# A change to a kernel

A Trainium2 kernel in Tile for eight cores. Each change is traced through the code before it is run; then its result is given, and at the end why.

## The inputs

From the reference program:

~~~python
kernel_name = 'mk_seq_preln_d1_jaxref_r8_a20de1'
~~~

The reference program's inputs, by name, type and shape, before any split over the cores:

~~~text
L0_attn_x: bfloat16 [8, 512, 128]
L0_attn_Wq: bfloat16 [128, 128]
L0_attn_bq: bfloat16 [128]
L0_attn_Wk: bfloat16 [128, 128]
L0_attn_bk: bfloat16 [128]
L0_attn_Wv: bfloat16 [128, 128]
L0_attn_bv: bfloat16 [128]
L0_attn_Wo: bfloat16 [128, 128]
L0_attn_bo: bfloat16 [128]
L0_ffn_Wqkv: bfloat16 [6, 128, 3072]
L0_ffn_q_scale: bfloat16 [6, 64]
L0_ffn_k_scale: bfloat16 [6, 64]
L0_ffn_Wo: bfloat16 [6, 1024, 128]
L0_ffn_ln_g: bfloat16 [6, 128]
L0_ffn_ln_b: bfloat16 [6, 128]
L0_ffn_W1: bfloat16 [6, 128, 682]
L0_ffn_b1: bfloat16 [6, 682]
L0_ffn_W2: bfloat16 [6, 341, 128]
L0_ffn_b2: bfloat16 [6, 128]
~~~

## The kernel

This version passes the check below.

~~~python
import numpy as np
import ml_dtypes
import concourse.bass as bass
import concourse.tile as tile
from concourse import mybir
BF = mybir.dt.bfloat16
F32 = mybir.dt.float32
AF = mybir.ActivationFunctionType
ALU = mybir.AluOpType
PSUM = bass.MemoryType.PSUM
DEPTH = 6
S = 512
C = 256
NC = S // C
CAP, FLOOR = 60.0, -69.0
def input_shard_spec():
    return {"L0_attn_x": (("core_a", "core_b", "hbm"), None, None)}
def _rotations():
    half = np.arange(0, 64, 2, dtype=np.float64)
    freq = 1.0 / 10000.0 ** (half / 64)
    base = (half + 0.4 * 64) / (1.4 * 64)
    def mat(p, sign):
        c, s = np.cos(p * freq), np.sin(p * freq)
        z = base ** (sign * p / 16.0)
        m = np.zeros((64, 64))
        i = np.arange(32)
        m[i, i] = c * z
        m[i + 32, i] = -s * z
        m[i + 32, i + 32] = c * z
        m[i, i + 32] = s * z
        out = np.zeros((128, 128))
        out[:64, :64] = m
        out[64:, 64:] = m
        return out
    mats = [mat(p, 1) for p in range(64)] + [mat(p, -1) for p in range(64)] + [mat(p, -1) for p in range(-32, 0)]
    return np.concatenate(mats, axis=1)
def _consts():
    p = np.arange(128)
    ident = np.eye(128)
    center = np.eye(128) - 1.0 / 128
    mean = np.full((128, 128), 1.0 / 128)
    j = p % 64
    i = np.arange(32)
    keep = np.where(j[:, None] < 32, i[None, :] <= j[:, None], i[None, :] >= j[:, None] - 32)
    cap, masked = (v / (8.0 * 65536.0) for v in (CAP, FLOOR))
    m64 = np.tile(np.where(keep, cap, masked), (1, 2))
    first = m64.copy()
    first[0:32, 0:32] = masked
    sel = np.zeros((128, 2, 32))
    exp_ = np.zeros((128, 2, 128))
    for b in range(2):
        for a in range(2):
            sel[64 * a:64 * a + 64, b, 2 * b + a] = 1.0
            for g in range(4):
                exp_[32 * g + 2 * b + a, b, 64 * a:64 * a + 64] = 1.0
    parts = dict(ident=ident, center=center, mean=mean, m64=m64, first=first, sel=sel.reshape(128, 64), exp_=exp_.reshape(128, 256))
    offs, o = {}, 0
    for k, v in parts.items():
        offs[k] = (o, o + v.shape[1])
        o += v.shape[1]
    return np.concatenate(list(parts.values()), axis=1), offs
def kernel(tc, ins, outs):
    nc = tc.nc
    out = outs[0]
    cnp, coff = _consts()
    const_d = nc.inline_tensor(cnp.astype(ml_dtypes.bfloat16), name="const_blob")
    rot_d = nc.inline_tensor(_rotations().astype(ml_dtypes.bfloat16), name="rot_blob")
    SYNC = mybir.DependencyInfo(mybir.DependencyClass.Sync, mybir.DependencyReason.DATA)
    NOSYNC = mybir.DependencyInfo(mybir.DependencyClass.NoSync, mybir.DependencyReason.DATA)
    from contextlib import ExitStack
    with ExitStack() as es:
        pool = lambda name, bufs, **k: es.enter_context(tc.tile_pool(name=name, bufs=bufs, **k))
        cp = pool("cp", 1)
        wp = pool("wp", 2)
        ap_ = pool("ap", 1)
        ps = pool("ps", 1, space=PSUM)
        dp = pool("dp", 1, space=bass.MemoryType.DRAM)
        def psum(c, dt=F32, shape=(128, 512)):
            return ps.tile(list(shape), dt, tag="g%d" % c, name="g%d" % c, bufs=4)
        def act(c, shape, dt, name, bufs=1):
            return ap_.tile(list(shape), dt, tag="%s_%d" % (name, c), name="%s_%d" % (name, c), bufs=bufs)
        def acc(out, lhsT, rhs, start, stop):
            return nc.tensor.matmul(out, lhsT, rhs, start=start, stop=stop, skip_group_check=True)
        def mm(out, lhsT, rhs):
            return nc.tensor.matmul(out, lhsT, rhs, start=True, stop=True)
        table = [None, None]
        def ln_exp_table(c, after=None):
            p = nc.scalar.preload_act_table_set("natural_log_exp_and_others")
            if after is not None:
                tc.add_manual_dep(p.ins, after.ins.name, NOSYNC, reason="table")
            table[c] = p
        def act_fn(c, *a, **k):
            f = nc.scalar.activation(*a, **k)
            if table[c] is not None:
                tc.add_manual_dep(f.ins, table[c].ins.name, NOSYNC, reason="table")
                table[c] = None
            return f
        x_tok = cp.tile([128, 4, 128], BF, name="x_tok")
        nc.sync.dma_start(out=x_tok[:], in_=ins["L0_attn_x"][0].rearrange("(n p) d -> p n d", p=128))
        cb = cp.tile([128, cnp.shape[1]], BF, name="cb")
        nc.scalar.dma_start(out=cb[:], in_=const_d[:])
        K = {k: cb[:, a:b] for k, (a, b) in coff.items()}
        wraw = cp.tile([128, 2, 128], BF, name="wraw")
        nc.sync.dma_start(out=wraw[:, 0, :], in_=ins["L0_attn_Wq"][:, :])
        nc.scalar.dma_start(out=wraw[:, 1, :], in_=ins["L0_attn_Wk"][:, :])
        NV = 13
        vt = cp.tile([6, NV, 128], BF, name="vt")
        vt0 = cp.tile([4, 4, 128], BF, name="vt0")
        nc.gpsimd.memset(vt0[:], 0.0)
        nc.gpsimd.memset(vt[:], 0.0)
        wq0 = cp.tile([128, 2, 4, 4, 32], BF, name="wq0")
        nc.gpsimd.memset(wq0[:], 0.0)
        v0 = cp.tile([128, 4, 16, 32], BF, name="v0")
        nc.gpsimd.memset(v0[:, 0:2], 0.0)
        nc.gpsimd.memset(v0[:, 0:2, :, 8:9], 1.0)
        with nc.allow_non_contiguous_dma(reason="small vectors"):
            nc.sync.dma_start(out=vt0[0:4, 0, :].rearrange("s (g d) -> s g d", g=4)[:, :, 0:8],
                              in_=ins["L0_attn_bq"][:].rearrange("(s g d) -> s g d", s=4, g=4))
            nc.scalar.dma_start(out=vt0[0:4, 1, :].rearrange("s (g d) -> s g d", g=4)[:, :, 0:8],
                                in_=ins["L0_attn_bk"][:].rearrange("(s g d) -> s g d", s=4, g=4))
            nc.sync.dma_start(out=vt0[0:1, 2, :], in_=ins["L0_attn_bv"][:].rearrange("(o d) -> o d", o=1))
            nc.scalar.dma_start(out=vt0[0:1, 3, :], in_=ins["L0_attn_bo"][:].rearrange("(o d) -> o d", o=1))
        w0 = cp.tile([128, 2, 128], BF, name="w0")
        nc.sync.dma_start(out=w0[:, 0, :], in_=ins["L0_attn_Wv"][:, :])
        nc.scalar.dma_start(out=w0[:, 1, :], in_=ins["L0_attn_Wo"][:, :])
        for i in range(2):
            nc.vector.tensor_copy(out=wq0[:, i, :, :, 0:8],
                                  in_=wraw[:, i, :].rearrange("p (s g d) -> p s g d", s=4, g=4))
        cols = []
        for half in range(2):
            for jj, n in enumerate((114, 114, 113)):
                cols.append((341 * half + 114 * jj, n))
        loads = []
        for r in range(2):
            loads.append((vt[0:6, 0, 64 * r:64 * r + 64], ins["L0_ffn_q_scale"][:, :]))
            loads.append((vt[0:6, 1, 64 * r:64 * r + 64], ins["L0_ffn_k_scale"][:, :]))
        loads.append((vt[0:6, 2, :], ins["L0_ffn_ln_g"][:, :]))
        loads.append((vt[0:6, 3, :], ins["L0_ffn_ln_b"][:, :]))
        loads.append((vt[0:6, 4, :], ins["L0_ffn_b2"][:, :]))
        for jj, (o, n) in enumerate(cols):
            loads.append((vt[0:6, 5 + jj, 0:n], ins["L0_ffn_b1"][:, o:o + n]))
        with nc.allow_non_contiguous_dma(reason="small vectors"):
            for i, (o, s) in enumerate(loads):
                nc.sync.dma_start(out=o, in_=s)
        qsr = cp.tile([128, 2, 6, 64], BF, name="qsr")
        for i, n in enumerate(("q", "k")):
            src = ins["L0_ffn_%s_scale" % n][:, :].rearrange("(o l) d -> o l d", o=1).to_broadcast([128, 6, 64])
            nc.sync.dma_start(out=qsr[:, i], in_=src)
        def load_layer(l):
            W = {}
            W["qkv"] = wp.tile([128, 3072], BF, name="wqkv")
            nc.sync.dma_start(out=W["qkv"][:], in_=ins["L0_ffn_Wqkv"][l])
            W["o"] = wp.tile([128, 8, 128], BF, name="wo")
            nc.sync.dma_start(out=W["o"][:], in_=ins["L0_ffn_Wo"][l].rearrange("(h p) f -> p h f", p=128))
            W["1"] = wp.tile([128, 682], BF, name="w1")
            nc.sync.dma_start(out=W["1"][:], in_=ins["L0_ffn_W1"][l])
            W["2"] = wp.tile([114, 3, 128], BF, name="w2")
            nc.sync.dma_start(out=W["2"][:, 0:2, :], in_=ins["L0_ffn_W2"][l, 0:228].rearrange("(j p) f -> p j f", j=2))
            nc.sync.dma_start(out=W["2"][0:113, 2, :], in_=ins["L0_ffn_W2"][l, 228:341])
            return W
        Ws = {0: load_layer(0)}
        rot = cp.tile([128, 160, 128], BF, name="rot")
        for b in (0, 2, 1, 3):
            nc.sync.dma_start(out=rot[:, 40 * b:40 * b + 40, :],
                              in_=rot_d[:, 5120 * b:5120 * b + 5120].rearrange("p (n d) -> p n d", d=128))
        clampb = cp.tile([128, 2], F32, name="clampb")
        nc.vector.memset(clampb[:, 0:1], -65536e-24)
        nc.vector.memset(clampb[:, 1:2], 65536e-24)
        epsb = cp.tile([128, 1], F32, name="epsb")
        nc.vector.memset(epsb[:], 1e-5)
        V0 = cp.tile([128, 4, 4], F32, name="V0")
        pt = psum(0, BF, (128, 4, 4))
        for b in range(4):
            nc.tensor.transpose(pt[:, b, :], vt0[0:4, b, :], K["ident"][0:4, 0:4])
        nc.vector.tensor_copy(out=V0[:], in_=pt[:])
        def prepare():
            V = cp.tile([128, NV, 6], F32, name="V")
            pt = psum(1, BF, (128, NV, 6))
            for b in range(11):
                nc.tensor.transpose(pt[:, b, :], vt[0:6, b, :], K["ident"][0:6, 0:6])
            nc.vector.tensor_copy(out=V[:, 0:11], in_=pt[:, 0:11])
            Vb = cp.tile([128, 6], BF, name="Vb")
            nc.vector.tensor_copy(out=Vb[:], in_=V[:, 3])
            def away_from_zero(src, shape, dt, nm):
                ab = cp.tile(shape, dt, name=nm + "a")
                res = cp.tile(shape, dt, name=nm)
                nc.vector.tensor_scalar(out=ab[:], in0=src, scalar1=-1.0, scalar2=None, op0=ALU.mult)
                nc.vector.tensor_tensor(out=ab[:], in0=ab[:], in1=src, op=ALU.max)
                nc.vector.tensor_scalar(out=ab[:], in0=ab[:], scalar1=1e-12, scalar2=1e-12, op0=ALU.is_lt, op1=ALU.mult)
                nc.vector.tensor_tensor(out=res[:], in0=ab[:], in1=src, op=ALU.add)
                return res
            qs = away_from_zero(V[:, 0:2], [128, 2, 6], F32, "qs")
            qr = away_from_zero(qsr[:], [128, 2, 6, 64], BF, "qr")
            wn = cp.tile([128, 2, 6], F32, name="wn")
            nc.vector.tensor_tensor(out=wn[:], in0=qs[:], in1=qs[:], op=ALU.mult)
            nc.vector.reciprocal(wn[:], wn[:])
            return V, Vb, qr, wn
        def prepare_layer(l, W):
            V, Vb, qr, wn = vecs
            pb = psum(1)
            for j in range(6):
                o, n = cols[j]
                mm(pb[0:n, j:j + 1], W["1"][:, o:o + n], Vb[:, l:l + 1])
            W["b1"] = wp.tile([128, 6], F32, name="b1p")
            pbv = pb[:, 0:6].rearrange("p (h j) -> p h j", h=2)
            bv = W["b1"][:].rearrange("p (h j) -> p h j", h=2)
            vv = V[:, 5:11, l].rearrange("p (h j) -> p h j", h=2)
            nc.vector.tensor_tensor(out=bv[0:114, :, 0:2], in0=pbv[0:114, :, 0:2], in1=vv[0:114, :, 0:2], op=ALU.add)
            nc.vector.tensor_tensor(out=bv[0:113, :, 2:3], in0=pbv[0:113, :, 2:3], in1=vv[0:113, :, 2:3], op=ALU.add)
            for i in range(2):
                for b in range(4):
                    o = 1024 * i + 256 * b
                    w = W["qkv"][:, o:o + 256].rearrange("p (h d) -> p h d", h=4)
                    nc.gpsimd.tensor_tensor(out=w, in0=w, in1=qr[:, i, l, None, :].to_broadcast([128, 4, 64]),
                                            op=ALU.mult)
            W["sel"] = wp.tile([128, 2, 64], BF, name="sel")
            for i in range(2):
                nc.vector.tensor_scalar(out=W["sel"][:, i], in0=K["sel"], scalar1=wn[:, i, l:l + 1], scalar2=None,
                                        op0=ALU.mult)
            return W
        bo0 = cp.tile([128, 1], F32, name="bo0")
        bvb = cp.tile([128, 1], BF, name="bvb")
        nc.vector.tensor_copy(out=bvb[:], in_=V0[:, 2, 0:1])
        pb = psum(0)
        mm(pb[:, 0:1], w0[:, 1, :], bvb[:])
        nc.vector.tensor_tensor(out=bo0[:], in0=pb[:, 0:1], in1=V0[:, 3, 0:1], op=ALU.add)
        kks = [cp.tile([128, 8, 4, 96], BF, name="kk%d" % i) for i in range(NC)]
        VO = [cp.tile([128, 16, 65], BF, name="vo%d" % t) for t in range(4)]
        VE = [cp.tile([128, 16, 65], BF, name="ve%d" % t) for t in range(4)]
        VE2 = cp.tile([128, 16, 65], BF, name="ve2b")
        qk0 = act(1, [128, 2, 4, S], BF, "qk")
        q0, k0 = qk0[:, 0], qk0[:, 1]
        rd_all = cp.tile([128, DEPTH, 2, 4, 8], F32, name="rd_all")
        rd0_all = cp.tile([128, NC, 4, 2, 4], F32, name="rd0_all")
        x1 = [cp.tile([128, C], F32, name="x1_%d" % c) for c in range(NC)]
        def init_buffers():
            nc.gpsimd.memset(v0[:, 2:4], 0.0)
            nc.gpsimd.memset(v0[:, 2:4, :, 8:9], 1.0)
            nc.gpsimd.memset(kks[0][:, :, 0, 0:32], 0.0)
            nc.gpsimd.memset(VE[0][0:32], 0.0)
            for t in range(4):
                nc.gpsimd.memset(VO[t][:, :, 64:65], 1.0)
        def normalized(c, xs, res, g=None):
            pm = psum(c)
            mm(pm[:, 0:C], K["center"], xs)
            sq = act(c, [128, C], BF, "ln_sq")
            nc.scalar.activation(out=sq[:], in_=pm[:, 0:C], func=AF.Square)
            pv = psum(c)
            mm(pv[:, 0:C], K["mean"], sq[:])
            lv = act(c, [128, C], F32, "ln_lv")
            act_fn(c, out=lv[:], in_=pv[:, 0:C], func=AF.Ln, bias=epsb[:])
            nc.scalar.activation(out=lv[:], in_=lv[:], func=AF.Exp, scale=-0.5)
            if g is None:
                nc.vector.tensor_tensor(out=res, in0=pm[:, 0:C], in1=lv[:], op=ALU.mult)
            else:
                nc.vector.scalar_tensor_tensor(out=res, in0=pm[:, 0:C], scalar=g, in1=lv[:],
                                               op0=ALU.mult, op1=ALU.mult)
        def shifted(c, h, hprev, name):
            xs = act(c, [128, C], BF, name)
            nc.gpsimd.tensor_copy(out=xs[0:64, :], in_=h[0:64, :])
            nc.gpsimd.tensor_copy(out=xs[64:128, 1:C], in_=h[64:128, 0:C - 1])
            if hprev is None:
                nc.gpsimd.memset(xs[64:128, 0:1], 0.0)
            else:
                nc.gpsimd.tensor_copy(out=xs[64:128, 0:1], in_=hprev[64:128, C - 1:C])
            return xs
        def residual(c):
            return act(c, [128, C], F32, "h", bufs=4)
        def clamp(s):
            nc.vector.tensor_scalar(out=s, in0=s, scalar1=CAP * 8.0 ** 0.5, scalar2=FLOOR * 8.0 ** 0.5,
                                    op0=ALU.min, op1=ALU.max)
        def attn0(c):
            ptr = psum(c, BF, (128, C))
            for t in range(2):
                nc.tensor.transpose(ptr[:, 128 * t:128 * t + 128], x_tok[:, 2 * c + t, :], K["ident"])
            xT = act(c, [128, C], BF, "xsA")
            nc.vector.tensor_copy(out=xT[:], in_=ptr[:])
            xn = act(c, [128, C], BF, "xnF")
            normalized(c, xT[:], xn[:])
            tok = slice(C * c, C * c + C)
            pv = psum(c)
            for t in range(2):
                mm(pv[:, 128 * t:128 * t + 128], xn[:, 128 * t:128 * t + 128], w0[:, 0, :])
            nc.vector.tensor_copy(out=v0[:, 2 * c:2 * c + 2, :, 0:8],
                                  in_=pv[:, 0:256].rearrange("p (t h d) -> p t h d", t=2, h=16))
            on = act(c, [128, 2, 16, 8], BF, "gl", bufs=3)
            for s in range(4):
                pq = psum(c)
                for i in range(2):
                    mm(pq[:, C * i:C * i + C], wq0[:, i, s].rearrange("p g d -> p (g d)"), xn[:])
                for i, dst in enumerate((q0, k0)):
                    nc.vector.tensor_scalar(out=dst[:, s, tok], in0=pq[:, C * i:C * i + C],
                                            scalar1=V0[:, i, s:s + 1], scalar2=None, op0=ALU.add)
                P = [[] for _ in range(4)]
                for g2 in range(0, 4, 2):
                    if c == 1:
                        sps = [psum(c) for _ in range(2)]
                        for kt in range(2):
                            for b in range(2):
                                r = slice(32 * (g2 + b), 32 * (g2 + b) + 32)
                                mm(sps[b][:, C * kt:C * kt + C], k0[r, s, 128 * kt:128 * kt + 128], q0[r, s, tok])
                        for b in range(2):
                            clamp(sps[b][:])
                            p = act(c, [128, 512], BF, "p", bufs=4 + 4 * c)
                            nc.scalar.activation(out=p[:], in_=sps[b][:], func=AF.Exp, scale=8.0 ** -0.5)
                            P[g2 + b] += [p[:, C * kt:C * kt + C] for kt in range(2)]
                    sps = [psum(c) for _ in range(2)]
                    for kt, q in ((2 * c, 0), (2 * c + 1, 128)):
                        for b in range(2):
                            r = slice(32 * (g2 + b), 32 * (g2 + b) + 32)
                            o = sps[b][:, 0:256] if q == 0 else sps[b][:, 256:384]
                            mm(o, k0[r, s, 128 * kt:128 * kt + 128], q0[r, s, C * c + q:C * c + C])
                    for b in range(2):
                        clamp(sps[b][:, 0:384])
                        p = act(c, [128, 384], BF, "p", bufs=4 + 4 * c)
                        nc.scalar.activation(out=p[:], in_=sps[b][:, 0:384], func=AF.Exp, scale=8.0 ** -0.5)
                        P[g2 + b] += [p[:, 0:256], p[:, 256:384]]
                        d = p[:, 0:384].rearrange("p (b t) -> p b t", b=3)[:, 0:3:2]
                        nc.gpsimd.affine_select(out=d, in_=d, pattern=[[0, 2], [1, 128]], base=0, channel_multiplier=-1,
                                                compare_op=ALU.is_ge, fill=0.0)
                po = psum(c)
                n = len(P[0])
                for kt in range(n):
                    for g in range(4):
                        qs_ = slice(128, 256) if kt == n - 1 else slice(0, 256)
                        acc(po[32 * g:32 * g + 32, qs_], v0[:, kt, 4 * s + g, :], P[g][kt], kt == 0, kt == n - 1)
                oS = act(c, [128, C], BF, "on", bufs=4)
                nc.vector.tensor_copy(out=oS[:], in_=po[:, 0:C])
                pf = psum(c, BF, (128, C))
                for t in range(2):
                    nc.tensor.transpose(pf[:, 128 * t:128 * t + 128], oS[:, 128 * t:128 * t + 128], K["ident"])
                o = pf[:, 0:256].rearrange("p (t g d) -> p t g d", t=2, g=4)
                rd = rd0_all[:, c, s]
                nc.vector.reciprocal(rd, o[:, :, :, 8])
                nc.vector.tensor_tensor(out=on[:, :, 4 * s:4 * s + 4, :], in0=o[:, :, :, 0:8],
                                        in1=rd[:, :, :, None].to_broadcast([128, 2, 4, 8]), op=ALU.mult)
            ptr = psum(c, BF, (128, C))
            for t in range(2):
                nc.tensor.transpose(ptr[:, 128 * t:128 * t + 128], on[:, t].rearrange("p h d -> p (h d)"), K["ident"])
            oT = act(c, [128, C], BF, "m", bufs=3)
            nc.vector.tensor_copy(out=oT[:], in_=ptr[:])
            py = psum(c)
            mm(py[:, 0:C], w0[:, 1, :], oT[:])
            nc.vector.scalar_tensor_tensor(out=x1[c][:], in0=py[:, 0:C], scalar=bo0[:], in1=xT[:], op0=ALU.add, op1=ALU.add)
            x1b = act(c, [128, C], BF, "xsF")
            nc.vector.tensor_copy(out=x1b[:], in_=x1[c][:])
            h = residual(c)
            normalized(c, x1b[:], h[:])
            return h
        xalt = {}
        def attn(l, c, W, h, hprev):
            xs = shifted(c, h, hprev, "xsA")
            kk = kks[c]
            VEl = [VE[0], VE[1], (VE[2], VE2)[l % 2], VE[3]]
            qk = act(c, [128, 2, 8, C], BF, "qk")
            sq = [act(c, [128, 8, C], BF, "w"), act(c, [128, 8, C], BF, "u")]
            rb = act(c, [128, 2, 8, C], BF, "rb")
            flat = lambda t: t.rearrange("p h t -> p (h t)")
            def project(i, hp2):
                h2 = slice(2 * hp2, 2 * hp2 + 2)
                pq = psum(c)
                for b in range(2):
                    f = 1024 * i + 128 * (2 * hp2 + b)
                    mm(pq[:, C * b:C * b + C], W["qkv"][:, f:f + 128], xs[:])
                act_fn(c, out=flat(qk[:, i, h2]), in_=pq[:], func=AF.Copy)
                e = nc.vector if i == 1 or hp2 > 1 else nc.gpsimd
                e.tensor_tensor(out=flat(sq[i][:, h2]), in0=flat(qk[:, i, h2]), in1=flat(qk[:, i, h2]), op=ALU.mult)
            def norms(i):
                pn = psum(c)
                for b in range(2):
                    for g in range(4):
                        acc(pn[32 * g:32 * g + 32, 0:C], W["sel"][:, i, 32 * b:32 * b + 32], sq[i][:, 2 * g + b, :],
                            b == 0, b == 1)
                for _ in range(5):
                    mm(pn[:, C:2 * C], K["ident"], sq[i][:, 0, :])
                n2 = act(c, [128, C], F32, "n2", bufs=2)
                act_fn(c, out=n2[:], in_=pn[:, 0:C], func=AF.Relu, scale=65536.0, bias=clampb[:, 0:1])
                act_fn(c, out=n2[:], in_=n2[:], func=AF.Ln, bias=clampb[:, 1:2])
                r = act(c, [128, C], BF, "r", bufs=2)
                act_fn(c, out=r[:], in_=n2[:], func=AF.Exp, scale=-0.5)
                return r
            def broadcast(i, r, gs):
                prs = {g: psum(c) for g in gs}
                for b in range(2):
                    for g in gs:
                        rg = slice(32 * g, 32 * g + 32)
                        mm(prs[g][:, C * b:C * b + C], K["exp_"][rg, 128 * b:128 * b + 128], r[rg, :])
                for g in gs:
                    act_fn(c, out=flat(rb[:, i, 2 * g:2 * g + 2]), in_=prs[g][:], func=AF.Copy)
            qv = qk[:].rearrange("p i h (m t) -> p i h m t", m=4)
            rv = rb[:].rearrange("p i h (m t) -> p i h m t", m=4)
            def rotate(i, base, t0, dsts, nm=4):
                pr = psum(c, shape=(128, 16, 8, 4))
                for n in range(16):
                    mm(pr[:, n, :, 0:nm], rot[:, base + n, :], qv[:, i, :, 0:nm, t0 + n])
                for m0, m1, dst in dsts:
                    nc.vector.tensor_tensor(out=dst.rearrange("p h m n -> p n h m"), in0=pr[:, :, :, m0:m1],
                                            in1=rv[:, i, :, m0:m1, t0:t0 + 16].rearrange("p h m n -> p n h m"),
                                            op=ALU.mult)
            def values():
                for t in range(2):
                    T = 2 * c + t
                    for hh in range(2):
                        pv = psum(c)
                        mm(pv[:], xs[:, 128 * t:128 * t + 128], W["qkv"][:, 2048 + 512 * hh:2560 + 512 * hh])
                        act_fn(c, out=VO[T][:, 8 * hh:8 * hh + 8, 0:64],
                               in_=pv[:].rearrange("p (h d) -> p h d", h=8), func=AF.Copy)
                    nc.sync.dma_start(out=VEl[T][32:128], in_=VO[T][0:96])
                    if T == 1:
                        nc.sync.dma_start(out=(VE[2], VE2)[l % 2][0:32], in_=VO[1][96:128])
                    if T in (0, 2):
                        nc.sync.dma_start(out=VEl[T + 1][0:32], in_=VO[T][96:128])
            def scores(G):
                sps = [psum(c, shape=(128, 2, 4, 2, 32)) for _ in range(2)]
                for t in range(2):
                    for hp in range(4):
                        for e in range(2):
                            for mq in range(2):
                                for a in range(2):
                                    ra = slice(64 * a, 64 * a + 64)
                                    m = 2 * t + mq
                                    mm(sps[a][64 * mq:64 * mq + 64, t, hp, e, :],
                                       kk[ra, 4 * G + hp, m, 32 * e:32 * e + 64],
                                       qq[ra, 4 * G + hp, m, 32 * e:32 * e + 32])
                for a in range(2):
                    v = sps[a][:].rearrange("p t h e q -> p t h (e q)")
                    for t, k in ((slice(0, 1), "first"), (slice(1, 2), "m64")) if c == 0 else ((slice(0, 2), "m64"),):
                        n = 4 * (t.stop - t.start)
                        o = v[:, t].rearrange("p t h x -> p (t h) x")
                        nc.vector.tensor_tensor(out=o, in0=o, in1=K[k][:, None, :].to_broadcast([128, n, 64]), op=ALU.min)
                P = []
                for a in range(2):
                    p = act(c, [128, 2, 4, 2, 32], BF, "p", bufs=4 + 4 * c)
                    act_fn(c, out=p[:], in_=sps[a][:], func=AF.Exp, scale=8.0 * 65536.0)
                    P.append(p)
                return P
            def combine(G, t, P):
                T = 2 * c + t
                ons = []
                for mq in range(2):
                    rm = slice(64 * mq, 64 * mq + 64)
                    po = psum(c)
                    o = po[:, 0:260].rearrange("p (h d) -> p h d", h=4)
                    for h2 in range(2):
                        for a in range(2):
                            for hs in range(2):
                                for e in range(2):
                                    hp = 2 * hs + h2
                                    r0 = 32 * (2 * hs + e)
                                    mm(o[r0:r0 + 32, 2 * h2 + a, :], P[a][rm, t, hp, e, :],
                                       (VEl, VO)[e][T][rm, 2 * (4 * G + hp) + a, :])
                    on = act(c, [128, 4, 64], BF, "on", bufs=4)
                    rd = rd_all[:, l, c, 2 * t + mq, 4 * G:4 * G + 4]
                    nc.vector.reciprocal(rd, o[:, :, 64])
                    nc.vector.tensor_tensor(out=on[:], in0=o[:, :, 0:64],
                                            in1=rd[:, :, None].to_broadcast([128, 4, 64]), op=ALU.mult)
                    ons.append(on)
                return ons
            def collect(G, t, ons):
                ptr = psum(c, BF, (128, 2, 2, 128))
                for mq in range(2):
                    onv = ons[mq][:].rearrange("p h d -> p (h d)")
                    for h2 in range(2):
                        nc.tensor.transpose(ptr[:, mq, h2, :], onv[:, 128 * h2:128 * h2 + 128], K["ident"])
                dst = oT[:, 4 * G:4 * G + 4, 128 * t:128 * t + 128].rearrange("p (s h) (m t) -> p m h s t", s=2, m=2)
                for mq in range(2):
                    nc.vector.tensor_copy(out=dst[:, mq], in_=ptr[:, mq].rearrange("p h (s t) -> p h s t", s=2))
            for i in (1, 0):
                for hp2 in range(4):
                    project(i, hp2)
            rk = norms(1)
            rq = norms(0)
            values()
            broadcast(1, rk, range(4))
            qq = act(c, [128, 8, 4, 64], BF, "w")
            for b in range(4):
                rotate(1, 64 + 16 * b, 16 * b, [(0, 4, kk[:, :, :, 32 + 16 * b:48 + 16 * b])])
                if b % 2:
                    broadcast(0, rq, (b - 1, b))
            xa = act(0, [128, 8, 1, 32], BF, "xalt", bufs=2) if c == 0 else None
            for b in range(2):
                n = slice(16 * b, 16 * b + 16)
                d = [(0, 3, kk[:, :, 1:4, n])]
                if c == 0:
                    d.append((3, 4, xa[:, :, :, n]))
                rotate(1, 128 + 16 * b, 32 + 16 * b, d, 4 if c == 0 else 3)
            if c == 0:
                xalt[l] = xa
            else:
                nc.gpsimd.tensor_copy(out=kk[:, :, 0:1, 0:32], in_=xalt[l][:])
            for b in range(4):
                rotate(0, 16 * b, 16 * b, [(0, 4, qq[:, :, :, 16 * b:16 * b + 16])])
            oT = act(c, [128, 8, C], BF, "u")
            Ps = [scores(G) for G in range(2)]
            todo = []
            for G in range(2):
                for t in range(2):
                    todo.append((G, t, combine(G, t, Ps[G])))
                    if len(todo) > 1:
                        collect(*todo.pop(0))
            collect(*todo.pop(0))
            py = psum(c)
            for hp in range(8):
                nc.tensor.matmul(py[:, 0:C], W["o"][:, hp, :], oT[:, hp, :], start=hp == 0, stop=hp == 7)
            h1 = residual(c)
            nc.vector.tensor_tensor(out=h1[:], in0=py[:, 0:C], in1=h[:], op=ALU.add)
            return h1
        def ffn(l, c, W, h, hprev):
            V = vecs[0]
            xs = shifted(c, h, hprev, "xsF")
            xn = act(c, [128, C], BF, "xnF")
            normalized(c, xs[:], xn[:], V[:, 2, l:l + 1])
            ms, pfs = [], []
            for j in range(3):
                n = cols[j][1]
                pf = psum(c)
                for half in range(2):
                    o = cols[3 * half + j][0]
                    last = mm(pf[0:n, C * half:C * half + C], W["1"][:, o:o + n], xn[:])
                pfs.append(pf)
            for j in range(3):
                n = cols[j][1]
                pf = pfs[j]
                gl = act(c, [128, C], BF, "gl", bufs=3)
                ge = nc.scalar.activation(out=gl[0:n], in_=pf[0:n, C:2 * C], func=AF.Gelu, bias=W["b1"][0:n, 3 + j:4 + j])
                m = act(c, [128, C], BF, "m", bufs=3)
                nc.vector.scalar_tensor_tensor(out=m[0:n], in0=pf[0:n, 0:C], scalar=W["b1"][0:n, j:j + 1], in1=gl[0:n],
                                               op0=ALU.add, op1=ALU.mult)
                ms.append(m)
            ln_exp_table(c, ge)
            pz = psum(c)
            for j in range(3):
                n = cols[j][1]
                nc.tensor.matmul(pz[:, 0:C], W["2"][0:n, j, :], ms[j][0:n], start=j == 0, stop=j == 2)
            h2 = residual(c)
            nc.vector.scalar_tensor_tensor(out=h2[:], in0=pz[:, 0:C], scalar=V[:, 4, l:l + 1], in1=h[:],
                                           op0=ALU.add, op1=ALU.add)
            return h2
        ln_exp_table(0)
        hs = [attn0(0)]
        init_buffers()
        vecs = prepare()
        prepare_layer(0, Ws[0])
        hs.append(attn0(1))
        for l in range(DEPTH):
            W = Ws[l]
            mid = [None, None]
            nxt = [None, None]
            for c in range(NC):
                mid[c] = attn(l, c, W, hs[c], hs[c - 1] if c else None)
                nxt[c] = ffn(l, c, W, mid[c], mid[c - 1] if c else None)
                if c == 0 and l + 1 < DEPTH:
                    Ws[l + 1] = prepare_layer(l + 1, load_layer(l + 1))
            hs = nxt
        mine = cp.tile([128, 4, 128], BF, name="mine")
        every = act(0, [128, 8, 4, 128], BF, "rb")
        for c in range(NC):
            fin = act(c, [128, C], BF, "xnF")
            nc.vector.tensor_tensor(out=fin[:], in0=hs[c][:], in1=x1[c][:], op=ALU.add)
            ptr = psum(c, BF, (128, 2, 128))
            for t in range(2):
                nc.tensor.transpose(ptr[:, t, :], fin[:, t:C:2], K["ident"])
            nc.vector.tensor_copy(out=mine[:, 2 * c:2 * c + 2, :], in_=ptr[:])
        with tc.collective(replica_groups=[list(range(8))], shared_outs=[every[:]], sems=1) as cc:
            (recv,) = cc.sems
            cc.remote_dma_broadcast_einops(every[:].rearrange("p r n d -> p r (n d)"),
                                           mine[:].rearrange("p n d -> p (n d)"),
                                           remote_sem=recv, repeat="R p f -> S p R f")
            cc.wait_inc(recv, 16, acquire=[every[:]])
        for c in range(NC):
            nc.sync.dma_start(out=out[:, C * c:C * c + C, :].rearrange("r (p n) d -> p r n d", n=2),
                              in_=every[:, :, 2 * c:2 * c + 2, :])
~~~

## The check

Each version is built for the chip and then run in the instruction-level simulator with its race detector on. The run must end, and the outputs must be finite and agree with the reference within bounds. A version can fail by a data race, a semaphore race, a deadlock, NaN or inf, wrong values, a read of memory that it has not written, or a refusal by the build. The simulator fills memory that was never written with NaN and refuses most reads of bytes that still belong to an earlier tile. Tile gives a tile its slot at its first write; tiles of one tag take their slots in the order in which the code first writes them, while other ready work may be reordered; a deadlock over slots is found when the kernel is built.

## Change 1, to the kernel above

~~~diff
--- before.py
+++ after.py
@@ -34,6 +34,18 @@
         return out
     mats = [mat(p, 1) for p in range(64)] + [mat(p, -1) for p in range(64)] + [mat(p, -1) for p in range(-32, 0)]
     return np.concatenate(mats, axis=1)
+def _tables():
+    half = np.arange(0, 64, 2, dtype=np.float64)
+    freq = 1.0 / 10000.0 ** (half / 64)
+    base = (half + 0.4 * 64) / (1.4 * 64)
+    p = np.arange(S, dtype=np.float64)[:, None]
+    out = np.zeros((S, 2, 2, 64))
+    for i, sign in enumerate((1, -1)):
+        z = 256.0 * base ** (sign * (p - S // 2) / 16.0)
+        c, s = np.cos(p * freq) * z, np.sin(p * freq) * z
+        out[:, i, 0] = np.concatenate([c, c], 1)
+        out[:, i, 1] = np.concatenate([-s, s], 1)
+    return out.reshape(4, 128, 256).transpose(1, 0, 2).reshape(128, 1024)
 def _consts():
     p = np.arange(128)
     ident = np.eye(128)
@@ -65,6 +77,7 @@
     cnp, coff = _consts()
     const_d = nc.inline_tensor(cnp.astype(ml_dtypes.bfloat16), name="const_blob")
     rot_d = nc.inline_tensor(_rotations().astype(ml_dtypes.bfloat16), name="rot_blob")
+    table_d = nc.inline_tensor(_tables().astype(ml_dtypes.bfloat16), name="table_blob")
     SYNC = mybir.DependencyInfo(mybir.DependencyClass.Sync, mybir.DependencyReason.DATA)
     NOSYNC = mybir.DependencyInfo(mybir.DependencyClass.NoSync, mybir.DependencyReason.DATA)
     from contextlib import ExitStack
@@ -195,7 +208,7 @@
             nc.vector.tensor_tensor(out=wn[:], in0=qs[:], in1=qs[:], op=ALU.mult)
             nc.vector.reciprocal(wn[:], wn[:])
             return V, Vb, qr, wn
-        def prepare_layer(l, W):
+        def prepare_layer(l, W, scaled=True):
             V, Vb, qr, wn = vecs
             pb = psum(1)
             for j in range(6):
@@ -207,6 +220,8 @@
             vv = V[:, 5:11, l].rearrange("p (h j) -> p h j", h=2)
             nc.vector.tensor_tensor(out=bv[0:114, :, 0:2], in0=pbv[0:114, :, 0:2], in1=vv[0:114, :, 0:2], op=ALU.add)
             nc.vector.tensor_tensor(out=bv[0:113, :, 2:3], in0=pbv[0:113, :, 2:3], in1=vv[0:113, :, 2:3], op=ALU.add)
+            if not scaled:
+                return W
             for i in range(2):
                 for b in range(4):
                     o = 1024 * i + 256 * b
@@ -339,6 +354,8 @@
                 nc.tensor.transpose(ptr[:, 128 * t:128 * t + 128], on[:, t].rearrange("p h d -> p (h d)"), K["ident"])
             oT = act(c, [128, C], BF, "m", bufs=3)
             nc.vector.tensor_copy(out=oT[:], in_=ptr[:])
+            return first_out(c, oT, xT)
+        def first_out(c, oT, xT):
             py = psum(c)
             mm(py[:, 0:C], w0[:, 1, :], oT[:])
             nc.vector.scalar_tensor_tensor(out=x1[c][:], in0=py[:, 0:C], scalar=bo0[:], in1=xT[:], op0=ALU.add, op1=ALU.add)
@@ -499,6 +516,8 @@
                     if len(todo) > 1:
                         collect(*todo.pop(0))
             collect(*todo.pop(0))
+            return project_out(c, W, oT, h)
+        def project_out(c, W, oT, h):
             py = psum(c)
             for hp in range(8):
                 nc.tensor.matmul(py[:, 0:C], W["o"][:, hp, :], oT[:, hp, :], start=hp == 0, stop=hp == 7)
@@ -552,15 +571,198 @@
                 if c == 0 and l + 1 < DEPTH:
                     Ws[l + 1] = prepare_layer(l + 1, load_layer(l + 1))
             hs = nxt
+        lim = cp.tile([128, 4], F32, name="lim")
+        nc.vector.memset(lim[:, 0:1], float(1.0))
+        nc.vector.memset(lim[:, 1:2], float(1e-3))
+        def unsafe():
+            fl = cp.tile([128, 2, 4], F32, name="fl")
+            fb = cp.tile([128, 2], BF, name="fb")
+            ri = cp.tile([1, 1], mybir.dt.int32, name="ri")
+            parts = [rd0_all[:].rearrange("p c s t g -> p (c s t g)")]
+            parts += [rd_all[:, a:b].rearrange("p l c m h -> p (l c m h)") for a, b in ((0, DEPTH - 1), (DEPTH - 1, DEPTH))]
+            nc.vector.memset(fl[:], 1.0)
+            for i, r in enumerate(parts):
+                nc.vector.tensor_reduce(out=fl[:, 0, i:i + 1], in_=r, op=ALU.min, axis=mybir.AxisListType.X)
+                nc.vector.tensor_reduce(out=fl[:, 1, i:i + 1], in_=r, op=ALU.max, axis=mybir.AxisListType.X)
+            nc.vector.tensor_reduce(out=lim[:, 2:3], in_=fl[:, 0], op=ALU.min, axis=mybir.AxisListType.X)
+            nc.vector.tensor_reduce(out=lim[:, 3:4], in_=fl[:, 1], op=ALU.max, axis=mybir.AxisListType.X)
+            nc.vector.tensor_tensor(out=fb[:, 0:1], in0=lim[:, 2:3], in1=lim[:, 0:1], op=ALU.is_gt)
+            nc.vector.tensor_tensor(out=fb[:, 1:2], in0=lim[:, 3:4], in1=lim[:, 1:2], op=ALU.is_lt)
+            pf = psum(0)
+            mm(pf[0:1, 0:1], fb[:, 0:1], fb[:, 1:2])
+            nc.vector.tensor_scalar(out=ri[:], in0=pf[0:1, 0:1], scalar1=127.5, scalar2=None, op0=ALU.is_lt)
+            return nc.values_load(ri[0:1, 0:1], min_val=0, max_val=1)
+        arena = rot[:].rearrange("p n d -> p (n d)")
+        def carve(shape, dt, o=[0]):
+            n = int(np.prod(shape[1:]))
+            size = n * (2 if dt == F32 else 1)
+            a = arena[:, o[0]:o[0] + size]
+            o[0] += size
+            assert o[0] <= 160 * 128
+            if dt == F32:
+                a = a.bitcast(F32)
+            names = "abcd"[:len(shape) - 1]
+            return a.rearrange("p (%s) -> p %s" % (" ".join(names), " ".join(names)),
+                               **dict(zip(names, shape[1:])))
+        def exact():
+            kT = carve([128, 8, S], BF)
+            qT = carve([128, 8, 128], BF)
+            tab = carve([128, 2, 2, 64], BF)
+            X = carve([128, 8, 64], F32)
+            Y = carve([128, 8, 64], F32)
+            n2 = carve([128, 8], F32)
+            xb = carve([128, 8, 64], BF)
+            sc = carve([128, 2, 256], F32)
+            P = carve([128, 2, 256], BF)
+            PT = carve([128, 4, 128], BF)
+            st = carve([128, 8], F32)
+            on = carve([128, 128], BF)
+            sc0, P0 = sc.rearrange("p a n -> p (a n)"), P.rearrange("p a n -> p (a n)")
+            def rows(s, p, scale, nb):
+                nc.vector.tensor_reduce(out=st[:, 0:nb], in_=s, op=ALU.max, axis=mybir.AxisListType.X)
+                nc.vector.tensor_scalar(out=st[:, 0:nb], in0=st[:, 0:nb], scalar1=-scale, scalar2=None, op0=ALU.mult)
+                for b in range(nb):
+                    nc.scalar.activation(out=p[:, b], in_=s[:, b], func=AF.Exp, scale=scale, bias=st[:, b:b + 1])
+            def first():
+                k = act(1, [128, 2, 4, S], BF, "qk")
+                xTs, ons, hs = [], [], []
+                for c in range(NC):
+                    ptr = psum(c, BF, (128, C))
+                    for t in range(2):
+                        nc.tensor.transpose(ptr[:, 128 * t:128 * t + 128], x_tok[:, 2 * c + t, :], K["ident"])
+                    xT = act(c, [128, C], BF, "xsA")
+                    nc.vector.tensor_copy(out=xT[:], in_=ptr[:])
+                    xn = act(c, [128, C], BF, "xnF")
+                    normalized(c, xT[:], xn[:])
+                    xTs.append(xT)
+                    for s in range(4):
+                        for i in range(2):
+                            pq = psum(c)
+                            mm(pq[:, 0:C], wq0[:, i, s].rearrange("p g d -> p (g d)"), xn[:])
+                            nc.vector.tensor_scalar(out=k[:, i, s, C * c:C * c + C], in0=pq[:, 0:C],
+                                                    scalar1=V0[:, i, s:s + 1], scalar2=None, op0=ALU.add)
+                for T in range(4):
+                    n = 128 * T + 128
+                    c = T // 2
+                    if T % 2 == 0:
+                        oT = act(c, [128, C], BF, "m", bufs=3)
+                    for h in range(16):
+                        s, g = h // 4, h % 4
+                        r = slice(32 * g, 32 * g + 32)
+                        pS = psum(c)
+                        mm(pS[:, 0:n], k[r, 0, s, 128 * T:128 * T + 128], k[r, 1, s, 0:n])
+                        nc.vector.tensor_copy(out=sc0[:, 0:n], in_=pS[:, 0:n])
+                        nc.gpsimd.affine_select(out=sc0[:, n - 128:n], in_=sc0[:, n - 128:n], pattern=[[-1, 128]], base=0,
+                                                channel_multiplier=1, compare_op=ALU.is_ge, fill=-1e30)
+                        rows(sc0[:, None, 0:n], P0[:, None, 0:n], 8.0 ** -0.5, 1)
+                        pt = psum(c, BF, (128, 4, 128))
+                        for j in range(T + 1):
+                            nc.tensor.transpose(pt[:, j, :], P0[:, 128 * j:128 * j + 128], K["ident"])
+                        nc.vector.tensor_copy(out=PT[:, 0:T + 1], in_=pt[:, 0:T + 1])
+                        po = psum(c)
+                        for j in range(T + 1):
+                            acc(po[:, 0:32], PT[:, j], v0[:, j, h, :], j == 0, j == T)
+                        nc.vector.reciprocal(st[:, 4:5], po[:, 8:9])
+                        nc.vector.tensor_scalar(out=on[:, 8 * h:8 * h + 8], in0=po[:, 0:8], scalar1=st[:, 4:5], scalar2=None,
+                                                op0=ALU.mult)
+                    ptr = psum(c, BF, (128, C))
+                    nc.tensor.transpose(ptr[:, 0:128], on, K["ident"])
+                    nc.vector.tensor_copy(out=oT[:, 128 * (T % 2):128 * (T % 2) + 128], in_=ptr[:, 0:128])
+                    if T % 2:
+                        hs.append(first_out(c, oT, xTs[c]))
+                return hs
+            def layer_attn(l, c, W, h, hprev):
+                xs = shifted(c, h, hprev, "xsA")
+                oT = act(c, [128, 8, C], BF, "u")
+                for t in range(2):
+                    T = 2 * c + t
+                    tok = slice(128 * t, 128 * t + 128)
+                    nc.sync.dma_start(out=tab, in_=table_d[:, 256 * T:256 * T + 256].rearrange("p (i b d) -> p i b d", i=2, b=2))
+                    for hh in range(2):
+                        pv = psum(c)
+                        mm(pv[:], xs[:, tok], W["qkv"][:, 2048 + 512 * hh:2560 + 512 * hh])
+                        nc.vector.tensor_copy(out=VO[T][:, 8 * hh:8 * hh + 8, 0:64],
+                                              in_=pv[:].rearrange("p (h d) -> p h d", h=8))
+                        for i in range(2):
+                            pq = psum(c)
+                            mm(pq[:], xs[:, tok], W["qkv"][:, 1024 * i + 512 * hh:1024 * i + 512 * hh + 512])
+                            nc.vector.tensor_copy(out=X, in_=pq[:].rearrange("p (h d) -> p h d", h=8))
+                            nc.vector.tensor_tensor(out=Y, in0=X, in1=X, op=ALU.mult)
+                            nc.vector.tensor_reduce(out=n2, in_=Y, op=ALU.add, axis=mybir.AxisListType.X)
+                            nc.vector.tensor_scalar(out=n2, in0=n2, scalar1=1e-24, scalar2=65536.0, op0=ALU.max, op1=ALU.mult)
+                            nc.scalar.activation(out=n2, in_=n2, func=AF.Ln)
+                            nc.scalar.activation(out=n2, in_=n2, func=AF.Exp, scale=-0.5)
+                            nc.vector.tensor_tensor(out=X, in0=X, in1=n2[:, :, None].to_broadcast([128, 8, 64]), op=ALU.mult)
+                            nc.vector.tensor_tensor(out=X, in0=X, in1=qsr[:, i, l, None, :].to_broadcast([128, 8, 64]),
+                                                    op=ALU.mult)
+                            for a, b in ((0, 32), (32, 0)):
+                                nc.vector.tensor_tensor(out=Y[:, :, a:a + 32], in0=X[:, :, b:b + 32],
+                                                        in1=tab[:, i, 1, None, a:a + 32].to_broadcast([128, 8, 32]), op=ALU.mult)
+                            nc.vector.tensor_tensor(out=X, in0=X, in1=tab[:, i, 0, None, :].to_broadcast([128, 8, 64]),
+                                                    op=ALU.mult)
+                            nc.vector.tensor_tensor(out=xb, in0=X, in1=Y, op=ALU.add)
+                            pt = psum(c, BF, (128, 4, 128))
+                            xf = xb.rearrange("p h d -> p (h d)")
+                            for j in range(4):
+                                nc.tensor.transpose(pt[:, j, :], xf[:, 128 * j:128 * j + 128], K["ident"])
+                            hp = slice(4 * hh, 4 * hh + 4)
+                            nc.vector.tensor_copy(out=kT[:, hp, 128 * T:128 * T + 128] if i else qT[:, hp], in_=pt[:])
+                    Tp = max(T - 1, 0)
+                    for hp in range(8):
+                        pS = psum(c, shape=(128, 2, 256))
+                        for a in range(2):
+                            r = slice(64 * a, 64 * a + 64)
+                            mm(pS[:, a, :], qT[r, hp, :], kT[r, hp, 128 * Tp:128 * Tp + 256] if T else kT[r, hp, 0:256])
+                        nc.vector.tensor_copy(out=sc, in_=pS[:])
+                        lo = 96 if T else -32
+                        nc.gpsimd.affine_select(out=sc, in_=sc, pattern=[[0, 2], [1, 256]], base=-lo, channel_multiplier=-1,
+                                                compare_op=ALU.is_ge, fill=-1e30)
+                        nc.gpsimd.affine_select(out=sc, in_=sc, pattern=[[0, 2], [-1, 256]], base=lo + 32, channel_multiplier=1,
+                                                compare_op=ALU.is_ge, fill=-1e30)
+                        rows(sc, P, 8.0, 2)
+                        pt = psum(c, BF, (128, 4, 128))
+                        for a in range(2):
+                            for j in range(2):
+                                nc.tensor.transpose(pt[:, 2 * a + j, :], P[:, a, 128 * j:128 * j + 128], K["ident"])
+                        nc.vector.tensor_copy(out=PT, in_=pt[:])
+                        po = psum(c)
+                        for a in range(2):
+                            for j in range(1 if T == 0 else 2):
+                                acc(po[:, 128 * a:128 * a + 65], PT[:, 2 * a + j], VO[Tp + j][:, 2 * hp + a, :], j == 0,
+                                    T == 0 or j == 1)
+                        for a in range(2):
+                            nc.vector.reciprocal(st[:, 4 + a:5 + a], po[:, 128 * a + 64:128 * a + 65])
+                            nc.vector.tensor_scalar(out=on[:, 64 * a:64 * a + 64], in0=po[:, 128 * a:128 * a + 64],
+                                                    scalar1=st[:, 4 + a:5 + a], scalar2=None, op0=ALU.mult)
+                        ptr = psum(c, BF, (128, C))
+                        nc.tensor.transpose(ptr[:, 0:128], on, K["ident"])
+                        nc.vector.tensor_copy(out=oT[:, hp, tok], in_=ptr[:, 0:128])
+                return project_out(c, W, oT, h)
+            nc.vector.memset(kT, 0.0)
+            hs = first()
+            for l in range(DEPTH):
+                W = prepare_layer(l, load_layer(l), False)
+                mid, nxt = [None, None], [None, None]
+                for c in range(NC):
+                    mid[c] = layer_attn(l, c, W, hs[c], hs[c - 1] if c else None)
+                    nxt[c] = ffn(l, c, W, mid[c], mid[c - 1] if c else None)
+                hs = nxt
+            finish(hs)
         mine = cp.tile([128, 4, 128], BF, name="mine")
         every = act(0, [128, 8, 4, 128], BF, "rb")
-        for c in range(NC):
-            fin = act(c, [128, C], BF, "xnF")
-            nc.vector.tensor_tensor(out=fin[:], in0=hs[c][:], in1=x1[c][:], op=ALU.add)
-            ptr = psum(c, BF, (128, 2, 128))
-            for t in range(2):
-                nc.tensor.transpose(ptr[:, t, :], fin[:, t:C:2], K["ident"])
-            nc.vector.tensor_copy(out=mine[:, 2 * c:2 * c + 2, :], in_=ptr[:])
+        def finish(hs):
+            for c in range(NC):
+                fin = act(c, [128, C], BF, "xnF")
+                nc.vector.tensor_tensor(out=fin[:], in0=hs[c][:], in1=x1[c][:], op=ALU.add)
+                ptr = psum(c, BF, (128, 2, 128))
+                for t in range(2):
+                    nc.tensor.transpose(ptr[:, t, :], fin[:, t:C:2], K["ident"])
+                nc.vector.tensor_copy(out=mine[:, 2 * c:2 * c + 2, :], in_=ptr[:])
+        finish(hs)
+        bad = unsafe()
+        with tc.If(bad != 0):
+            table[0] = table[1] = None
+            exact()
         with tc.collective(replica_groups=[list(range(8))], shared_outs=[every[:]], sems=1) as cc:
             (recv,) = cc.sems
             cc.remote_dma_broadcast_einops(every[:].rearrange("p r n d -> p r (n d)"),
~~~

### Trace

1. The hunks in order.
   - `_tables()` builds a [128,1024] rotary table, and `table_d` holds it in DRAM.
   - `prepare_layer` gains `scaled`; False returns before the weight scaling and `sel`.
   - `first_out` and `project_out` are split out of `attn0` and `attn`.
   - `lim`, `fl`, `fb`, `ri` and `unsafe()` reduce `rd0_all` and `rd_all` to one register.
   - `carve` re-uses the `rot` tile as an arena.
   - `exact()` holds `first` and `layer_attn`, on tags such as qk_1, xsA, xnF, m, u, xsF, h and on PSUM tags g0 and g1.
   - `finish(hs)` wraps the output loop. It runs once outside `tc.If(bad != 0)` and once inside through `exact()`.

2. Are the helper splits sound? `first_out` and `project_out` are defined before `hs = [attn0(0)]` runs, and their operands are passed in. `x1`, `w0` and `bo0` come from the enclosing scope. The main path emits the same instructions as before.

3. Does `unsafe()` read unwritten bytes? `rd0_all` is [2,4,2,4], written at each `c`, `s`. `rd_all` is written at each `l`, `c`, `2*t+mq` and `4*G:4*G+4`, so all 8 columns are covered. `fl` is memset to 1.0, and `lim` columns 0 and 1 are memset. All is written. The new tiles are a few dozen bytes per partition.

4. Which way does the branch go? `parts` has 3 entries and `fl[:, 0]` has 4 columns, so column 3 keeps 1.0. The minimum in `lim[:, 2:3]` is therefore at most 1.0, and `is_gt` against `lim[:, 0:1]` = 1.0 gives 0 on each partition. The maximum is at least 1.0, and `is_lt` 1e-3 gives 0 too. The matmul gives 0, `0 < 127.5` gives 1, and `bad` is 1. The exact branch is taken on every run, so its code decides the result.

5. Arena space, in bf16 elements: kT 4096, qT to 5120, tab to 5376, X to 6400, Y to 7424, n2 to 7440, xb to 7952, sc to 8976, P to 9488, PT to 10000, st to 10016, on to 10144. The limit is 20480. Every F32 view starts at an even element. Earlier reads of `rot` are accesses to the same tile, so they are tracked. `kT` is memset before use, which covers the T = 0 read of `kT[r, hp, 0:256]`.

6. `first()`: q and k for both chunks are written before the T loop. For T=0, h=0, `pS[:, 0:128]` is written by one matmul on rows 0-31; h=1 takes a new `psum(c)` tile for rows 32-63. Each row group has its own bank. The select keeps p - j >= 0, which is causal. The probabilities are transposed to [keys, q], and `v0[:, j, h, :]` carries its ones in column 8. At T=3, n = 512 fits one bank and `sc0`. `acc` accumulates over full 128-row operands with start at j = 0. Output column 8h+d matches the main path's order. The values agree.

7. Tags in the branch: `xT` stays in xsA_c until `first_out(c, oT, xTs[c])`, and no other xsA_c tile is first written in between. h has 4 slots per chunk and holds hs, mid and nxt plus the main path's released ones. wp has 2 slots, and each layer takes one of each name. PSUM: at most `pm` and `pv`, or the three `pfs` and then `pz` after them, are held at once. No slot cycle is visible.

8. Rotation values: X is divided by 256 times its norm, and the table multiplies by 256, so q·k has unit scale and `rows(sc, P, 8.0, 2)` matches the main path's 8·65536 on 1/65536. `-s` meets `X[32:64]`, and `+s` meets `X[0:32]`, as in `mat`. The window for T>0 is j-p-96 >= 0 and p-j+128 >= 0, that is keys from q-32 to q; T=0 gives j-p+32 >= 0 and p-j >= 0. This is the same set as `keep` in `_consts`. Values are finite, since base^±16 stays near 5e8, and the fill of -1e30 times 8 fits fp32.

9. Score matmuls in `layer_attn`: `pS = psum(c, shape=(128, 2, 256))` is 2·256·4 = 2048 bytes, exactly one bank. The loop then issues
   `mm(pS[:, a, :], qT[r, hp, :], kT[r, hp, ...])` with `r = slice(64 * a, 64 * a + 64)`.
   For a = 0 the operands start at partition 0 with K = 64 (row tile 0), output bytes 0-1023. For a = 1 they start at partition 64 (row tile 64), output bytes 1024-2047 of the same bank, on all four quadrants. Is something ordering the two? Both are on TensorE, back to back, with no wait on each other. The Trainium skill's PSUM page states that different row tiles may not access one bank at the same time and that software must synchronise them; such writes raise `PSUM_COLLISION`, or silently wrong sums. The tensor engine page says matmuls on distinct row groups run concurrently, starting about 4 ns apart. Queue order thus does not separate them. Tile's own bank tracking gives TensorE pairs queue order only.

10. How does the old code treat this? In `scores`, `sps[a]` is a separate PSUM tile for each row tile. `broadcast` has one `prs[g]` per row group, `combine` takes a fresh `po` per `mq`, and `attn0` has `sps[b]`. The new `pS` drops that separation. The pair is hit at T = 0, hp = 0 of layer 0, and again for every hp, T, chunk and layer.

11. The rest of `layer_attn`: the transposes into `pt` and the `acc` into `po` use full 128-row operands, so there is no second row tile. For T = 0 the loop has one j, with start and stop both true. For a = 1 the start flag clears the bits of a bank whose a = 0 group is already complete, so no sum is lost. `VO[T]` is rewritten in columns 0:64, and column 64 keeps its ones. `ffn` uses `W["b1"]`, `W["1"]` and `W["2"]`, all set before the early return. `mine` is rewritten by the second `finish` before the broadcast.

12. Weighing: values, bounds, slots and space hold in the printed lines, and the build has no visible reason to refuse. The branch is forced to run, and its first score pair places two row tiles' matmuls in one PSUM bank with nothing between them. The forecast is a PSUM bank conflict reported by the race detector.

Verdict before the run: it fails with a data race (chance of passing: 10 in 100).

### Result

The version failed with a data race.

~~~text
concourse.bass_interp.WorkerRaceCondition: Worker process crashed during simulation: 1 (exit code 1), 2 (exit code 1), 3 (exit code 1), 4 (exit code 1), 5 (exit code 1), 6 (exit code 1), 7 (exit code 1), 8 (exit code 1)
Worker 1 raised bass_rust.PsumBankConflict: PSUM bank conflict (core 0): PE WRITE(g0_10982) and the earlier PE WRITE(g0_10982) both use PSUM bank 1, partitions 0-31, and nothing orders them: the earlier instruction is PE instruction #13420 and engine PE is only synchronized with PE instructions through #13402. PSUM collision: two Tensor Engine matmuls from different row tiles (stationary operands at SBUF partitions 0 and 64, tiling mode 64x128) write the same PSUM bank quadrant (partitions 0-127 and 0-127) without ordering. The PE array runs different row tiles of one tiling mode concurrently; [cut]
Prior Instruction I-10983 :  PE Matmult out=[dt.float32@g0_10982_set:[[512, 128], [1, 256]]] in=[dt.bfloat16@rot_158_set:[[20480, 64], [1, 256]], dt.bfloat16@rot_158_set+4096:[[20480, 64], [1, 128]]] start_tensor_calc=True stop_tensor_calc=True tile_size=(64, 128) tile_position=(0, 0) ldweights=False  layer=timed_kernel
Current Instruction I-10984 :  PE Matmult out=[dt.float32@g0_10982_set+256:[[512, 128], [1, 256]]] in=[dt.bfloat16@rot_158_set+1310720:[[20480, 64], [1, 256]], dt.bfloat16@rot_158_set+1314816:[[20480, 64], [1, 128]]] start_tensor_calc=True stop_tensor_calc=True tile_size=(64, 128) tile_position=(64, 0) ldweights=False  layer=timed_kernel
Prior Instruction Traceback:
File "kernel.py", line 765, in kernel
exact()
File "kernel.py", line 747, in exact
mid[c] = layer_attn(l, c, W, hs[c], hs[c - 1] if c else None)
File "kernel.py", line 715, in layer_attn
mm(pS[:, a, :], qT[r, hp, :], kT[r, hp, 128 * Tp:128 * Tp + 256] if T else kT[r, 
~~~

## Trying a fix

Step 9 names this fault: the two writes to g0_10982 in PSUM bank 1, I-10983 at tile_position (0, 0) and I-10984 at (64, 0), are the a = 0 and a = 1 matmuls into `pS`. The patch gives each of these two row tiles its own bank.

~~~diff
--- before.py
+++ after.py
@@ -710,9 +710,10 @@
                     Tp = max(T - 1, 0)
                     for hp in range(8):
-                        pS = psum(c, shape=(128, 2, 256))
+                        sps = [psum(c) for _ in range(2)]
                         for a in range(2):
                             r = slice(64 * a, 64 * a + 64)
-                            mm(pS[:, a, :], qT[r, hp, :], kT[r, hp, 128 * Tp:128 * Tp + 256] if T else kT[r, hp, 0:256])
-                        nc.vector.tensor_copy(out=sc, in_=pS[:])
+                            mm(sps[a][:, 0:256], qT[r, hp, :], kT[r, hp, 128 * Tp:128 * Tp + 256] if T else kT[r, hp, 0:256])
+                        for a in range(2):
+                            nc.vector.tensor_copy(out=sc[:, a], in_=sps[a][:, 0:256])
                         lo = 96 if T else -32
                         nc.gpsimd.affine_select(out=sc, in_=sc, pattern=[[0, 2], [1, 256]], base=-lo, channel_multiplier=-1,
~~~

Two live tiles of tag g0 or g1 hold separate banks, so row tiles 0 and 64 no longer meet. Both halves of `sc` are still written before the selects. One head pair now uses five PSUM tiles over four slots, with at most two held together before `pt`; each is released by its Vector reads, so no slot cycle arises. Other printed row slices use separate tiles. The later layers of the exact branch are still unrun, and a value or ordering fault there remains the main risk. Chance of passing: 85 in 100.

The patched version passed the check.

The run confirms that a bank per row tile removes the conflict, and that the rest of the exact branch passes for these inputs; the patched version was not run on a chip. The patch cures the fault: the two matmuls stay unordered but meet in no bank. It gives up the single copy into `sc` and holds one more PSUM slot per head pair. The printed code shows no other pair of row tiles that share a bank. As step 4 found, `bad` is 1 on every run, so the pass does not test the other side of the branch, on which the main path's result would be kept.

## Why change 1 failed

The deciding rule is stated by the Trainium skill's PSUM page: matmuls of different row tiles of one tiling mode may not write one bank quadrant unordered, and queue order does not separate them. Before the change, a separate PSUM tile for each row tile protected such pairs.

A chip would be harmed: that page measured `PSUM_COLLISION` (status 1004) for such pairs at four or more fp32 columns, and here there are 256. This kernel on a chip: not run.

The trace in hindsight. The forecast was right, by the real cause. Steps 9 and 10 decided it, and they hold. The arena offsets of step 5 recount to 10144. Step 7 has one slip, which changes nothing: in the branch a layer takes no `sel` tile, since `prepare_layer` returns before it, so it does not take one of each name. The simulation stopped at instructions issued in `exact()`, so the branch was taken in this run, as step 4 forecast. The pass of the patched version, same check, settles what steps 6, 7, 8 and 11 argued, for the simulator and these inputs.

To carry over. When a change packs several partial-partition matmuls into one PSUM tile, compare the start partitions of their operands: different row tiles of one tiling mode writing the same bank quadrant need separate banks, a real wait or an explicit drain, since TensorE queue order does not separate them.
